# A change to a kernel

A Trainium2 kernel in Tile for eight cores. Each change is traced through the code before it is run; then its result is given, and at the end why.

## The inputs

From the reference program:

~~~python
kernel_name = 'mk_vit_tower_d1_tok_img512_r4_0fbce1'
~~~

The reference program's inputs, by name, type and shape, before any split over the cores:

~~~text
x: bfloat16 [16, 128, 60, 108]
L0_tok_W: bfloat16 [128, 6272]
L0_tok_b: bfloat16 [128]
L0_attn_qkv_w: bfloat16 [384, 128]
L0_attn_qkv_b: bfloat16 [384]
L0_attn_out_w: bfloat16 [128, 128]
L0_attn_out_b: bfloat16 [128]
L0_ffn_ln1_g: bfloat16 [128]
L0_ffn_ln1_b: bfloat16 [128]
L0_ffn_Wq: bfloat16 [128, 128]
L0_ffn_bq: bfloat16 [128]
L0_ffn_Wk: bfloat16 [128, 128]
L0_ffn_bk: bfloat16 [128]
L0_ffn_Wv: bfloat16 [128, 128]
L0_ffn_bv: bfloat16 [128]
L0_ffn_Wo: bfloat16 [128, 128]
L0_ffn_bo: bfloat16 [128]
L0_ffn_gate_W: bfloat16 [128, 8]
L0_ffn_gate_b: bfloat16 [8]
L0_ffn_W1: bfloat16 [8, 128, 512]
L0_ffn_b1: bfloat16 [8, 512]
L0_ffn_W2: bfloat16 [8, 512, 128]
L0_ffn_b2: bfloat16 [8, 128]
~~~

## The kernel

This version passes the check below. Lines that stand in the diff are not repeated here, as marked.

~~~python
import numpy as np
import concourse.bass as bass
import concourse.tile as tile
from concourse import mybir
from concourse.masks import make_identity
F32 = mybir.dt.float32
BF16 = mybir.dt.bfloat16
F16 = mybir.dt.float16
ALU = mybir.AluOpType
ACTF = mybir.ActivationFunctionType
AX = mybir.AxisListType
T = 720
H = 8
# ... lines 14 to 20 stand in the diff
    inv = (1.0 / 10000.0 ** (np.arange(0, 16, 2, dtype=np.float32) / np.float32(16))).astype(np.float32)
    pos = np.zeros(T, np.float32)
    for c in range(4):
        pos[c * 128:(c + 1) * 128] = (c // 2) * 256 + np.arange(128) * 2 + c % 2
# ... lines 25 to 37 stand in the diff
        nc.vector.tensor_copy(self.idh[:], self.idf[:])
        self.neghalf = cp.tile([128, NCH], F32, name="neghalf")
        nc.vector.memset(self.neghalf[:], -0.5)
        self.ones0 = cp.tile([128, 128], BF16, name="ones0")
        nc.vector.memset(self.ones0[:], 0.0)
        nc.vector.memset(self.ones0[0:1, :], 1.0)
        self.x_sb = [self.big.tile([128, 60, 108], BF16, name=f"x{b}", tag=f"x{b}") for b in range(2)]
        self.wraw = self.big.tile([128, 6272], BF16, name="wraw", tag="bigA0")
        W, x = ins["L0_tok_W"], ins["x"]
        for lo, hi in ((0, 2096), (2096, 4192), (4192, 6272)):
            nc.sync.dma_start(out=self.wraw[:, lo:hi], in_=W[:, lo:hi])
        for lo, hi in ((0, 32), (32, 60)):
            nc.sync.dma_start(out=self.x_sb[0][:, lo:hi, :], in_=x[0, :, lo:hi, :])
        rows = cp.tile([40, 128], BF16, name="rows")
        nc.vector.memset(rows[:], 0.0)
        q = nc.scalar
        self.rows = rows
        self.qkvw = qkvw = cp.tile([128, 4, 128], BF16, name="qkvw")
        q.dma_start(out=qkvw[:, 0:3, :], in_=ins["L0_attn_qkv_w"][:, :].rearrange("(a p) c -> p a c", p=128))
        q.dma_start(out=qkvw[:, 3, :], in_=ins["L0_attn_out_w"][:, :])
        q.dma_start(out=rows[32:33, :], in_=ins["L0_tok_b"][:].unsqueeze(0))
        q.dma_start(out=rows[33:35, :], in_=ins["L0_attn_qkv_b"][0:256].rearrange("(a p) -> a p", p=128))
        q.dma_start(out=rows[35:36, :], in_=ins["L0_ffn_bq"][:].unsqueeze(0))
        q.dma_start(out=rows[36:37, :], in_=ins["L0_ffn_ln1_g"][:].unsqueeze(0))
        q.dma_start(out=rows[37:38, :], in_=ins["L0_ffn_ln1_b"][:].unsqueeze(0))
        cosd, sind = _rope_tables()
        sel = np.zeros((128, 8, 128), np.float16)
        sel[np.arange(8), np.arange(8), :] = 1.0
        hmd = np.tile(np.kron(np.eye(4), np.ones((16, 1))), (2, 1))
        self.tab = cp.tile([128, 2 * T + 12], F32, name="tab")
        nc.sync.dma_start(out=self.tab[:], in_=nc.inline_tensor(np.concatenate([cosd, sind, hmd, np.tile(np.arange(8, 0, -1), (128, 1))], 1).astype(np.float32), name="rope_tab")[:, :])
        self.cos, self.sin, self.hm = self.tab[:, 0:T], self.tab[:, T:2 * T], self.tab[:, 2 * T:2 * T + 4]
        self.w8 = self.tab[:, 2 * T + 4:2 * T + 12]
        for lo, hi in ((0, 32), (32, 60)):
            nc.sync.dma_start(out=self.x_sb[1][:, lo:hi, :], in_=x[1, :, lo:hi, :])
        brow = cp.tile([128, 5, 128], BF16, name="brow")
        nc.vector.memset(brow[:], 0.0)
        q.dma_start(out=brow[0:1, 0, :], in_=ins["L0_attn_qkv_b"][256:384].unsqueeze(0))
        q.dma_start(out=brow[0:1, 1, :], in_=ins["L0_attn_out_b"][:].unsqueeze(0))
        q.dma_start(out=brow[0:1, 2, :], in_=ins["L0_ffn_bv"][:].unsqueeze(0))
        q.dma_start(out=brow[0:1, 3, :], in_=ins["L0_ffn_bo"][:].unsqueeze(0))
        q.dma_start(out=brow[0:1, 4, 0:8], in_=ins["L0_ffn_gate_b"][:].unsqueeze(0))
        self.brow = brow
        w2 = cp.tile([128, 4, 128], BF16, name="w2nd")
        for i, n in enumerate(("Wq", "Wk", "Wv", "Wo")):
            nc.sync.dma_start(out=w2[:, i, :], in_=ins["L0_ffn_" + n][:, :])
        self.w2 = w2
        self.gateW = cp.tile([128, 8], BF16, name="gateW")
        nc.sync.dma_start(out=self.gateW[:], in_=ins["L0_ffn_gate_W"][:, :])
        self.b2p = cp.tile([128, 128], BF16, name="b2p")
        nc.vector.memset(self.b2p[:], 0.0)
        nc.sync.dma_start(out=self.b2p[0:8, :], in_=ins["L0_ffn_b2"][:, :])
        self.W1 = cp.tile([128, 8, 512], BF16, name="W1")
        self.W2 = cp.tile([128, 4, 8, 128], BF16, name="W2")
        self.sel = cp.tile([128, 8, 128], F16, name="sel")
        nc.sync.dma_start(out=self.sel[:], in_=nc.inline_tensor(sel, name="expert_sel")[:, :, :])
        self.b1p = cp.tile([128, 512], BF16, name="b1p")
        nc.gpsimd.memset(self.b1p[:], 0.0)
        nc.sync.dma_start(out=self.b1p[0:8, :], in_=ins["L0_ffn_b1"][:, :])
        nc.sync.dma_start(out=self.W1[:], in_=ins["L0_ffn_W1"][:, :, :].rearrange("e p f -> p e f"))
        for j in range(4):
            nc.sync.dma_start(out=self.W2[:, j], in_=ins["L0_ffn_W2"][:, j * 128:(j + 1) * 128, :].rearrange("e p d -> p e d"))
        self.wT = self.big.tile([128, 49, 128], BF16, name="wTok")
        self.vA = [[cp.tile([128, NCH, H, 17], F16, name=f"vA{b}{l}") for l in range(2)] for b in range(2)]
        self.mpad = [cp.tile([128, NCH, 128], F16, name=f"mpad{b}") for b in range(2)]
        self.mv = [[cp.tile([128, NCH, 2], F32, name=f"mv{b}{l}") for l in range(3)] for b in range(2)]
        self.mine = cp.tile([128, 2, NCH, 128], BF16, name="mine")
        for b in range(2):
            nc.gpsimd.memset(self.mine[:, b, 5, :], 0.0)
            for l in range(2):
                nc.gpsimd.memset(self.vA[b][l][:], 1.0)
            nc.gpsimd.memset(self.mpad[b][:], 0.0)
            for l in range(3):
                nc.gpsimd.memset(self.mv[b][l][:], 1.0)
    def setup2(self):
        nc, ins, cp, rows, qkvw = self.nc, self.ins, self.const, self.rows, self.qkvw
        ps = self.ms([128, 40], BF16)
# ... lines 115 to 126 stand in the diff
            s = src.rearrange("p (g r f) -> p g r f", r=2, f=4)
            nc.vector.tensor_scalar(d[:, :, 0, :], s[:, :, 1, :], -1.0, None, ALU.mult)
            nc.vector.tensor_copy(d[:, :, 1, :], s[:, :, 0, :])
        rot(wT[:, 4, :], wT[:, 0, :])
        rot(wT[:, 5, :], wT[:, 1, :])
        rot(rI[:, :], self.idb[:, :])
        self.wT1 = wT
        qb = cp.tile([128, 2], BF16, name="qb16")
        nc.vector.tensor_scalar(qb[:, 0:1], self.cols[:, 33:34], 0.25, None, ALU.mult)
        nc.vector.tensor_copy(qb[:, 1:2], self.cols[:, 34:35])
        ps = self.ms([128, 2], F32)
        nc.tensor.matmul(ps[:, :], lhsT=rI[:, :], rhs=qb[:, :], start=True, stop=True)
# ... lines 139 to 179 stand in the diff
        else:
            self.nc.vector.tensor_copy(out, in_)
    def tok_w(self, g):
        nc = self.nc
        v = self.wraw[:].rearrange("p (c k) -> p k c", k=49)
        ps = self.ms([128, 7, 128], BF16)
        for i in range(7):
# ... lines 187 to 192 stand in the diff
        self.h0T[b] = h0T
# ... lines 194 to 200 stand in the diff
            for i, kk in enumerate(order):
                if b == 0 and hf == 0 and i % 7 == 0:
                    if i == 0:
                        self.tok_w(gs[0])
                    if i < 42:
                        self.tok_w(gs[i // 7 + 1])
                    else:
                        self.setup2()
                kh, kw = divmod(kk, 7)
                lo = max(10 * hf, 1 if kh < 3 else 0)
                hi = min(10 * hf + 9, (62 - kh) // 3)
                wl = 1 if kw < 3 else 0
                wh = min(35, (110 - kw) // 3)
                nh, nw = hi - lo + 1, wh - wl + 1
                r0, c0 = 3 * lo + kh - 3, 3 * wl + kw - 3
                rhs = self.x_sb[b][:, r0:r0 + 3 * (nh - 1) + 1:3, c0:c0 + 3 * (nw - 1) + 1:3]
# ... lines 217 to 223 stand in the diff
                if two:
                    i = i.rearrange("p (t c) -> p t c", c=2)
                if b == 0:
                    nc.scalar.activation(dst, i, ACTF.Identity, bias=self.cols[:, 32:33])
                else:
                    nc.vector.tensor_scalar(dst, i, self.cols[:, 32:33], None, ALU.add)
# ... lines 230 to 247 stand in the diff
            nc.tensor.transpose(ps[0:CH[c], i, :], self.h0T[b][:, c * 128:c * 128 + CH[c]], self.idf[:])
        h0 = self.h0[b]
        if g < 2:
            self.copy(h0[:, 2 * g:2 * g + 2, :], ps[:])
        else:
            self.copy(h0[:, 4, :], ps[:, 0, :])
            self.copy(h0[0:80, 5, :], ps[0:80, 1, :])
        yield from self.front(b, 0, g, h0)
    def front(self, b, l, g, src):
        nc = self.nc
        mv = self.mv[b][l]
        cs = [2 * g, 2 * g + 1]
        q0, nq = GQ[g]
        sl = slice(q0, q0 + nq)
        st = self.work.tile([128, 2, 6], F32, name="bnst", tag="bnst")
        for i, c in enumerate(cs):
            nc.vector.bn_stats(st[0:CH[c], i, :], src[0:CH[c], c, :])
            nc.vector.bn_aggr(mv[0:CH[c], c, :], st[0:CH[c], i, :])
        ve = self.work.tile([128, 2], F32, name="ve", tag="ve")
        nc.vector.tensor_scalar(ve[:], mv[:, 2 * g:2 * g + 2, 1], 1e-5, None, ALU.add)
        rs = self.work.tile([128, 2], F32, name="rs", tag="rs")
        nc.gpsimd.tensor_tensor(out=rs[:], in0=ve[:], in1=self.neghalf[:, 0:2], op=ALU.pow)
        if l == 1:
            a = self.x2[b]
            aa = [a[:, c, :] for c in cs]
        else:
            a = self.work.tile([128, 2, 128], F16, name="a", tag="a", bufs=3)
            aa = [a[:, i, :] for i in range(2)]
# ... lines 276 to 282 stand in the diff
            nc.tensor.transpose(ps[:, i * 128:i * 128 + n], aa[i][0:n, :], self.idh[0:n, 0:n])
# ... lines 284 to 294 stand in the diff
            yield from self.qk2(b, g, aT, sl, nq)
        w, bi = (self.wT1[:, 2, :], 0) if l == 0 else (self.w2[:, 2, :], 2)
        vA = self.vA[b][l]
        ps = self.ms([128, 2, 128], F32)
        for i, c in enumerate(cs):
            n = CH[c]
            nc.tensor.matmul(ps[0:n, i, :], lhsT=aT[:, i * 128:i * 128 + n], rhs=w, start=(i == 0), stop=False, skip_group_check=True)
            nc.tensor.matmul(ps[0:n, i, :], lhsT=self.ones0[:, 0:n], rhs=self.brow[:, bi, :], start=False, stop=True, skip_group_check=True)
        pv = ps[:].rearrange("p c (h d) -> p c h d", h=H)
        if g < 2:
            self.copy(vA[:, 2 * g:2 * g + 2, :, 0:16], pv)
# ... lines 306 to 313 stand in the diff
            if self.boot:
                self.nc.scalar.activation(kM[:, j, sl], k[:, 0:nq], ACTF.Copy, scale=self.hm[:, j:j + 1])
            elif j < 3:
                self.nc.vector.tensor_scalar(kM[:, j, sl], k[:, 0:nq], self.hm[:, j:j + 1], None, ALU.mult)
            else:
                self.nc.gpsimd.tensor_scalar(kM[:, j, sl], k[:, 0:nq], self.hm[:, j:j + 1], 1.0, ALU.mult, ALU.mult)
    def qk1(self, b, g, aT, sl, nq):
        nc = self.nc
        for qk in (1, 0):
            p = self.ms([128, 2, 256], F32)
            nc.tensor.matmul(p[:, 0, 0:nq], lhsT=self.wT1[:, qk, :], rhs=aT[:, 0:nq], start=True, stop=True, skip_group_check=True)
            nc.tensor.matmul(p[:, 1, 0:nq], lhsT=self.wT1[:, 4 + qk, :], rhs=aT[:, 0:nq], start=False, stop=True, skip_group_check=True)
            u = self.work.tile([128, 256], F32, name="ru", tag="ru")
# ... lines 327 to 339 stand in the diff
        nc.tensor.matmul(p[:, 0, 0:nq], lhsT=self.w2[:, 1, :], rhs=aT[:, 0:nq], start=True, stop=True, skip_group_check=True)
# ... lines 341 to 360 stand in the diff
                            p = slice(64 * t, 64 * t + 64)
# ... lines 362 to 373 stand in the diff
            avl[0] = [self.psa.tile([128, 2, H, 17], F32, name=f"av{t}", tag=f"av{t}") for t in range(2)]
        av = avl[0]
        n = CH[kc]
        nqc = [128, nq - 128]
        for t in range(2):
            for r in range(2):
                h = 4 * t + 2 * hg + r
                for qc in range(2):
                    o = r * nq + qc * 128
                    for u in range(2):
                        p = slice(64 * u, min(n, 64 * u + 64))
                        nc.tensor.matmul(av[u][0:nqc[qc], qc, h, :], lhsT=E[p, t, o:o + nqc[qc]], rhs=vA[p, kc, h, :],
                                         start=(kc == 0 and h == 0 and qc == 0), stop=(kc == NCH - 1), skip_group_check=True, tile_position=(64 * u, 0))
        if kc < NCH - 1 or hg == 0:
            return
        R = self.work.tile([128, 2, H], F32, name="R", tag="R")
        ac = self.work.tile([128, 2, H, 17], F32, name="ac", tag="ac")
        at = self.work.tile([128, 2, 128], F16, name="at", tag="at", bufs=3)
        groups = [(128, slice(0, 2))] if nq == 256 else [(128, slice(0, 1)), (80, slice(1, 2))]
# ... lines 393 to 402 stand in the diff
        wo, bi, res, dst = (self.wT1[:, 3, :], 1, self.h0[b], self.h1[b]) if l == 0 else (self.w2[:, 3, :], 3, self.x2[b], self.y[b])
        pt = self.ms([128, 256], F16)
        for qc in range(2):
# ... lines 406 to 412 stand in the diff
            nc.tensor.matmul(po[0:n, qc, :], lhsT=aT[:, qc * 128:qc * 128 + n], rhs=wo, start=(qc == 0), stop=False, skip_group_check=True)
            nc.tensor.matmul(po[0:n, qc, :], lhsT=self.ones0[:, 0:n], rhs=self.brow[:, bi, :], start=False, stop=True, skip_group_check=True)
        for n, s in groups:
# ... lines 416 to 425 stand in the diff
        sl = slice(q0, q0 + nq)
# ... lines 427 to 436 stand in the diff
            nc.tensor.matmul(lg[0:n, i, :], lhsT=self.ones0[:, 0:n], rhs=self.brow[:, 4, 0:8], start=False, stop=True, skip_group_check=True)
        ls = work.tile([128, 2, 8], F32, name="ls", tag="ls")
        if g < 2:
            nc.vector.tensor_copy(ls[:], lg[:])
        else:
            nc.vector.memset(ls[:], 0.0)
            nc.vector.tensor_copy(ls[:, 0, :], lg[:, 0, :])
            nc.vector.tensor_copy(ls[0:80, 1, :], lg[0:80, 1, :])
        def bc(v):
            return v.unsqueeze(2).to_broadcast([128, 2, 8])
        mx = work.tile([128, 2], F32, name="mx", tag="mx")
        nc.vector.tensor_reduce(mx[:], ls[:], axis=AX.X, op=ALU.max)
        d = work.tile([128, 2, 8], F32, name="gd", tag="gd")
        nc.vector.tensor_tensor(out=d[:], in0=ls[:], in1=bc(mx[:]), op=ALU.subtract)
        ex = work.tile([128, 2, 8], F32, name="ex", tag="ex")
        nc.scalar.activation(ex[:], d[:], ACTF.Exp)
        eq = work.tile([128, 2, 8], F32, name="eq", tag="eq")
        nc.vector.tensor_scalar(eq[:], d[:], 0.0, None, ALU.is_ge)
        nc.vector.tensor_tensor(out=eq[:], in0=eq[:], in1=self.w8.unsqueeze(1).to_broadcast([128, 2, 8]), op=ALU.mult)
        me = work.tile([128, 2], F32, name="me", tag="me")
        nc.vector.tensor_reduce(me[:], eq[:], axis=AX.X, op=ALU.max)
        oh = work.tile([128, 2, 8], F32, name="oh", tag="oh")
        nc.vector.tensor_tensor(out=oh[:], in0=eq[:], in1=bc(me[:]), op=ALU.is_equal)
        mp = self.mpad[b][:, 2 * g:2 * g + 2, :]
        nc.vector.tensor_copy(mp[:, :, 0:8], oh[:])
        gs = work.tile([128, 2], F32, name="gs", tag="gs")
        nc.vector.tensor_reduce(gs[:], ex[:], axis=AX.X, op=ALU.add)
        gw = work.tile([128, 2], F32, name="gw", tag="gw")
# ... lines 465 to 526 stand in the diff
        nc.vector.scalar_tensor_tensor(out, th, 1.0, x, ALU.add, ALU.mult)
    def gather(self):
        nc, tc = self.nc, self.tc
        every = self.big.tile([128, 8, 2 * NCH * 128], BF16, name="every", tag="x0")
        with tc.collective(replica_groups=[list(range(8))], shared_outs=[every[:]], sems=1) as cc:
            (recv,) = cc.sems
            cc.remote_dma_broadcast_einops(every[:], self.mine[:].rearrange("p b c d -> p (b c d)"), remote_sem=recv, repeat="R p f -> S p R f")
            cc.wait_inc(recv, 16, acquire=[every[:]])
        out = self.outs[0]
        ev = every[:].rearrange("p r (b f) -> p (r b) f", b=2)
        for g in range(2):
            eng = nc.sync if g == 0 else nc.scalar
            eng.dma_start(out=out[:, g * 256:g * 256 + 256, :].rearrange("r (p c) d -> p r (c d)", c=2), in_=ev[:, :, g * 256:g * 256 + 256])
        nc.sync.dma_start(out=out[:, 512:640, :].rearrange("r p d -> p r d"), in_=ev[:, :, 512:640])
# ... lines 541 to 548 stand in the diff
            tc.tile_pool(name="big", bufs=1) as self.big,
            tc.tile_pool(name="one", bufs=1) as self.one,
            tc.tile_pool(name="work", bufs=2) as self.work,
            tc.tile_pool(name="epool", bufs=7) as self.epool,
            tc.tile_pool(name="pss", bufs=2, space=bass.MemoryType.PSUM) as self.pss,
            tc.tile_pool(name="psa", bufs=1, space=bass.MemoryType.PSUM) as self.psa,
            tc.tile_pool(name="psc", bufs=1, space=bass.MemoryType.PSUM) as self.psc,
            tc.tile_pool(name="psm", bufs=1, space=bass.MemoryType.PSUM) as self.psm,
        ):
            def both(shape, dt, nm):
                return [self.one.tile(shape, dt, name=f"{nm}{b}", tag=f"{nm}{b}") for b in range(2)]
            self.h0 = both([128, NCH, 128], F32, "h0")
            self.h1 = both([128, NCH, 128], F32, "h1")
            self.y = both([128, NCH, 128], F32, "y")
            self.x2 = both([128, NCH, 128], F16, "x2")
            self.tT = both([128, T], F16, "tT")
            qs = [both([128, T], F16, f"q{l}") for l in range(2)]
            k1 = both([128, 4, T], F16, "kM")
            self.q = [[qs[l][b] for l in range(2)] for b in range(2)]
            with tc.manual_schedule(engines={mybir.EngineType.PE}):
                self.setup()
# ... lines 570 to 592 stand in the diff
~~~

## The check

Each version is built for the chip and then run in the instruction-level simulator with its race detector on. The run must end, and the outputs must be finite and agree with the reference within bounds. A version can fail by a data race, a semaphore race, a deadlock, NaN or inf, wrong values, a read of memory that it has not written, or a refusal by the build. The simulator fills memory that was never written with NaN and refuses most reads of bytes that still belong to an earlier tile. Tile gives a tile its slot at its first write; tiles of one tag take their slots in the order in which the code first writes them, while other ready work may be reordered; a deadlock over slots is found when the kernel is built. The race detector takes semaphore waits and drains, with what follows from them, as order. Queue order serves between TensorE's matmuls and transposes, except in the row-tile case below; on another engine it does not order a compute instruction's write after an earlier compute instruction's read, whatever the distance. It also counts as data races, when nothing orders them, two engines on one PSUM bank and 32-partition quadrant, reads included; two matmuls from different row tiles of one tiling mode into one bank and quadrant; and two Pool instructions in which different Q7 cores both read or both write the same 16 partitions, the cores being counted from each operand's start partition. A wait on an engine's compute instruction covers its earlier compute instructions. Most reads of SBUF or PSUM bytes last written under another tensor's name are refused, padding included.

## Change 1, to the kernel above

~~~diff
--- before.py
+++ after.py
@@ -14,7 +14,9 @@
 NCH = 6
 CH = [128, 128, 128, 128, 128, 80]
 GQ = [(0, 256), (256, 256), (512, 208)]
-WAIT = None
+HOLD = "hold"
+INF = float("inf")
+SEM = 0.17
 def input_shard_spec():
     return {"x": (("core_a", "core_b", "hbm"), None, None, None)}
 def _rope_tables():
@@ -25,13 +27,127 @@
     pos[512:] = np.arange(512, 720)
     ang = pos[None, :] * inv[:, None]
     return np.tile(np.cos(ang), (16, 1)).astype(np.float32), np.tile(np.sin(ang), (16, 1)).astype(np.float32)
+class Engine:
+    def __init__(self, kern, real, name):
+        self._kern, self._real, self._name = kern, real, name
+    def __getattr__(self, fn):
+        real, kern, name = getattr(self._real, fn), self._kern, self._name
+        def call(*a, **k):
+            kern.account(name, fn, a, k)
+            return real(*a, **k)
+        return call
+class Engines:
+    def __init__(self, kern, nc):
+        self._nc = nc
+        for n in ("tensor", "vector", "scalar", "gpsimd"):
+            setattr(self, n, Engine(kern, getattr(nc, n), n))
+    def __getattr__(self, n):
+        return getattr(self._nc, n)
+class Chain:
+    def __init__(self, gen, want=None, light=False):
+        self.gen, self.ready, self.held, self.started, self.light = gen, 0.0, None, False, light
+        self.key, self.bank = want if want else (None, False)
 class Kern:
     def __init__(self, tc, ins, outs):
-        self.tc, self.nc, self.ins, self.outs = tc, tc.nc, ins, outs
+        self.tc, self.nc, self.ins, self.outs = tc, Engines(self, tc.nc), ins, outs
+        self.t = dict(tensor=0.0, vector=0.0, scalar=0.0, gpsimd=0.0)
+        self.now, self.on = 0.0, "tensor"
+        self.banks = dict(sc=[0.0, 0.0], ms=[0.0], cv=[0.0])
+        self.tags, self.held, self.avfree = ["sc"], None, 0.0
+    def account(self, eng, fn, a, k):
+        if "dma" in fn:
+            return
+        out = k.get("out", a[0] if a else None)
+        n = 1
+        for d in out.shape[1:]:
+            n *= d
+        if eng == "tensor":
+            c = (n / 2000 + 0.014) / 2 if k.get("tile_position") else n / 2000 + 0.008
+        elif eng == "scalar":
+            c = n * 0.000833 + 0.1
+        elif eng == "gpsimd":
+            c = n * 0.33 if k.get("op") == ALU.pow else n * 0.0026 + 0.1
+        else:
+            w = 6 if fn == "reciprocal" else 1
+            if fn == "bn_stats":
+                n = 128
+            if fn == "tensor_reduce":
+                n = 16
+            c = n * 0.00104 * w + 0.07
+        if eng == self.on:
+            start = max(self.t[eng], self.now if eng != "tensor" else 0)
+        else:
+            start = max(self.t[eng], self.now + SEM)
+        self.t[eng] = self.now = start + c
+        self.on = eng
+    def mark(self, key):
+        self.done[key] = self.now + SEM
+    def rel(self):
+        if self.held:
+            tag, i = self.held
+            self.banks[tag][i] = self.now + SEM
+            self.held = None
+    def bank_time(self):
+        return min(min(self.banks[t]) for t in self.tags)
+    def step(self, ch):
+        self.now, self.on, self.held = self.t["tensor"], "tensor", ch.held
+        ch.started = True
+        try:
+            want = next(ch.gen)
+        except StopIteration:
+            self.rel()
+            (self.hi if ch in self.hi else self.lo).remove(ch)
+            return
+        if want is HOLD:
+            ch.held, self.held = self.held, None
+            ch.ready, ch.key, ch.bank = 0.0, None, False
+            return
+        self.rel()
+        ch.held, ch.ready = None, self.now + SEM
+        ch.key, ch.bank = want
+    def pick(self):
+        now, nxt, live = self.t["tensor"] + 0.02, INF, 0
+        if self.pend:
+            first, ready, fn = self.pend[0]
+            r = max(ready, self.avfree if first else 0.0)
+            if r <= now:
+                return fn, 0
+            nxt = min(nxt, r)
+        for ch in self.hi + self.lo[:self.width]:
+            if not ch.started and not ch.light and live >= 3:
+                continue
+            live += ch.started and not ch.light
+            r = ch.ready
+            if ch.key is not None:
+                if ch.key not in self.done:
+                    continue
+                r = max(r, self.done[ch.key])
+            if ch.bank:
+                r = max(r, self.bank_time())
+            if r <= now:
+                return ch, 0
+            nxt = min(nxt, r)
+        return None, nxt
+    def fill(self, until):
+        while self.t["tensor"] < until:
+            ch, nxt = self.pick()
+            if isinstance(ch, Chain):
+                self.step(ch)
+            elif ch is not None:
+                self.pend.pop(0)
+                self.now, self.on = self.t["tensor"], "tensor"
+                ch()
+            else:
+                assert min(nxt, until) < INF
+                self.t["tensor"] = min(max(nxt, self.t["tensor"]), until)
+    def need(self, key):
+        while key not in self.done:
+            self.fill(self.t["tensor"] + 0.1)
+        self.fill(self.done[key])
     def setup(self):
         nc, ins, cp = self.nc, self.ins, self.const
         self.idf = cp.tile([128, 128], F32, name="idf")
-        make_identity(nc, self.idf[:])
+        make_identity(self.tc.nc, self.idf[:])
         self.idb = cp.tile([128, 128], BF16, name="idb")
         self.idh = cp.tile([128, 128], F16, name="idh")
         nc.vector.tensor_copy(self.idb[:], self.idf[:])
@@ -115,12 +231,14 @@
         nc.tensor.transpose(ps[:, :], rows[:, :], self.idb[0:40, 0:40])
         self.cols = cp.tile([128, 40], F32, name="cols")
         nc.vector.tensor_copy(self.cols[:], ps[:])
+        self.rel()
         ps = self.ms([128, 4, 128], BF16)
         for i in range(4):
             nc.tensor.transpose(ps[:, i, :], qkvw[:, i, :], self.idb[:])
         wT = cp.tile([128, 6, 128], BF16, name="wT1")
         nc.vector.tensor_scalar(wT[:, 0, :], ps[:, 0, :], 0.25, None, ALU.mult)
         nc.vector.tensor_copy(wT[:, 1:4, :], ps[:, 1:4, :])
+        self.rel()
         rI = cp.tile([128, 128], BF16, name="rI")
         def rot(dst, src):
             d = dst.rearrange("p (g r f) -> p g r f", r=2, f=4)
@@ -139,41 +257,14 @@
         self.qkb = cp.tile([128, 4], F32, name="qkb")
         nc.vector.tensor_copy(self.qkb[:, 0:2], qb[:, :])
         nc.vector.tensor_copy(self.qkb[:, 2:4], ps[:, :])
+        self.rel()
     def ms(self, shape, dt):
-        if self.boot:
-            return self.pss.tile(shape, dt, name="msb", tag="sc")
-        return self.psm.tile(shape, dt, name="ms", tag="ms")
-    def tick(self, budget):
-        live, steps = 0, 0
-        for ent in list(self.hi):
-            if ent[1] is None and live >= 3:
-                continue
-            if ent[1]:
-                ent[1] -= 1
-            elif steps < self.maxsteps:
-                try:
-                    ent[1] = next(ent[0])
-                    steps += ent[1] is not None
-                except StopIteration:
-                    self.hi.remove(ent)
-                    steps += 1
-                    continue
-            live += ent[1] is not None
-        self.credit = min(self.credit + budget, budget)
-        skip = 0
-        while self.credit > 0 and skip < min(len(self.lo), self.width):
-            try:
-                r = next(self.lo[skip])
-                if r is WAIT:
-                    skip += 1
-                else:
-                    self.credit -= r
-            except StopIteration:
-                self.lo.pop(skip)
-    def need(self, key, budget=0.8):
-        while key not in self.done:
-            assert self.hi or self.lo, key
-            self.tick(budget)
+        tag = min(self.tags, key=lambda t: min(self.banks[t]))
+        i = self.banks[tag].index(min(self.banks[tag]))
+        self.t["tensor"] = max(self.t["tensor"], self.banks[tag][i])
+        self.banks[tag][i] = INF
+        self.held = (tag, i)
+        return dict(sc=self.pss, ms=self.psm, cv=self.psc)[tag].tile(shape, dt, name="m" + tag, tag=tag)
     def copy(self, out, in_):
         if self.boot:
             self.nc.scalar.copy(out, in_)
@@ -187,6 +278,7 @@
             nc.tensor.transpose(ps[:, i, :], v[:, g * 7 + i, :], self.idb[:])
         eng = nc.scalar.copy if g % 2 == 0 else nc.vector.tensor_copy
         eng(self.wT[:, g * 7:(g + 1) * 7, :], ps[:])
+        self.rel()
     def conv(self, b):
         nc = self.nc
         h0T = self.one.tile([128, T], F32, name="h0T", tag=f"h0T{b}")
@@ -194,7 +286,12 @@
         gs = [3, 0, 1, 2, 4, 5, 6]
         order = [24] + [g * 7 + i for g in gs for i in range(7) if g * 7 + i != 24]
         for hf in range(2):
+            if b == 1:
+                yield None, False
+                yield ("cvfree", hf), False
+                self.banks["cv"][0] = INF
             if b == 0 and hf == 1:
+                self.avfree = INF
                 ps = self.psa.tile([128, 10, 36], F32, name="cv0", tag="av0")
             else:
                 ps = self.psc.tile([128, 10, 36], F32, name="cv", tag="cv")
@@ -217,7 +314,7 @@
                 nc.tensor.matmul(ps[:, lo - 10 * hf:hi + 1 - 10 * hf, wl:wh + 1], lhsT=self.wT[:, kk, :], rhs=rhs,
                                  start=(i == 0), stop=(i == 48))
                 if i < 48:
-                    yield 0.153
+                    yield HOLD
             flat = ps[:].rearrange("p a b -> p (a b)")
             def evac(dst, lo, hi, two):
                 i = flat[:, lo:hi]
@@ -230,18 +327,22 @@
             g1 = h0T[:, 256:512].rearrange("p (c t) -> p t c", c=2)
             if hf == 0:
                 evac(h0T[:, 0:256].rearrange("p (c t) -> p t c", c=2), 0, 256, True)
-                self.done.add(("h0T", b, 0))
+                self.mark(("h0T", b, 0))
                 evac(g1[:, 0:52, :], 256, 360, True)
             else:
                 evac(g1[:, 52:128, :], 0, 152, True)
                 evac(h0T[:, 512:720], 152, 360, False)
-                self.done.update({("h0T", b, 1), ("h0T", b, 2)})
-            yield 0.153 if b == 0 else 2.0
+                self.mark(("h0T", b, 1))
+                self.mark(("h0T", b, 2))
+            if (b, hf) == (0, 1):
+                self.avfree = self.now + SEM
+            else:
+                self.mark(("cvfree", b + hf))
+        if b == 1:
+            self.banks["cv"][0] = self.now + SEM
+            self.tags = ["ms", "cv"]
     def front0(self, b, g):
         nc = self.nc
-        while ("h0T", b, g) not in self.done:
-            yield None
-        yield 1
         ps = self.ms([128, 2, 128], F32)
         for i in range(2):
             c = 2 * g + i
@@ -276,7 +377,7 @@
         for i, c in enumerate(cs):
             n = CH[c]
             nc.vector.tensor_scalar(aa[i][0:n, :], src[0:n, c, :], mv[0:n, c, 0:1], rs[0:n, i:i + 1], ALU.subtract, ALU.mult)
-        yield 3
+        yield None, True
         ps = self.ms([128, 256], F16)
         for i, c in enumerate(cs):
             n = CH[c]
@@ -284,11 +385,11 @@
         if l == 2:
             aT = self.tT[b]
             nc.vector.tensor_scalar(aT[:, sl], ps[:, 0:nq], self.cols[:, 36:37], self.cols[:, 37:38], ALU.mult, ALU.add)
-            self.done.add(("front", b, l, g))
+            self.mark(("front", b, l, g))
             return
         aT = self.work.tile([128, 256], F16, name="aT", tag="aT", bufs=3)
         self.copy(aT[:, 0:nq], ps[:, 0:nq])
-        yield 0
+        yield None, True
         if l == 0:
             yield from self.qk1(b, g, aT, sl, nq)
         else:
@@ -306,8 +407,7 @@
         else:
             self.copy(vA[:, 4, :, 0:16], pv[:, 0])
             self.copy(vA[0:80, 5, :, 0:16], pv[0:80, 1])
-        yield 1
-        self.done.add(("front", b, l, g))
+        self.mark(("front", b, l, g))
     def masks(self, b, l, k, sl, nq):
         kM = self.kM[b][l]
         for j in range(4):
@@ -327,13 +427,15 @@
             w = self.work.tile([128, 256], F32, name="rw", tag="rw")
             nc.vector.scalar_tensor_tensor(u[:, 0:nq], p[:, 0, 0:nq], self.qkb[:, qk:qk + 1], self.cos[:, sl], ALU.add, ALU.mult)
             nc.vector.scalar_tensor_tensor(w[:, 0:nq], p[:, 1, 0:nq], self.qkb[:, 2 + qk:3 + qk], self.sin[:, sl], ALU.add, ALU.mult)
+            self.rel()
             if qk == 0:
                 nc.gpsimd.tensor_tensor(out=self.q[b][0][:, sl], in0=u[:, 0:nq], in1=w[:, 0:nq], op=ALU.add)
             else:
                 k = self.work.tile([128, 256], F16, name="k", tag="k")
                 (nc.gpsimd if self.boot else nc.vector).tensor_tensor(out=k[:, 0:nq], in0=u[:, 0:nq], in1=w[:, 0:nq], op=ALU.add)
                 self.masks(b, 0, k, sl, nq)
-            yield 0
+            self.now, self.on = self.t["tensor"], "tensor"
+            yield None, True
     def qk2(self, b, g, aT, sl, nq):
         nc = self.nc
         p = self.ms([128, 2, 256], F32)
@@ -341,20 +443,27 @@
         nc.tensor.matmul(p[:, 1, 0:nq], lhsT=self.w2[:, 0, :], rhs=aT[:, 0:nq], start=False, stop=True, skip_group_check=True)
         k = self.work.tile([128, 256], F16, name="k", tag="k")
         nc.vector.tensor_copy(k[:, 0:nq], p[:, 0, 0:nq])
+        nc.vector.tensor_scalar(self.q[b][1][:, sl], p[:, 1, 0:nq], self.cols[:, 35:36], 0.25, ALU.add, ALU.mult)
+        self.rel()
         self.masks(b, 1, k, sl, nq)
-        nc.vector.tensor_scalar(self.q[b][1][:, sl], p[:, 1, 0:nq], self.cols[:, 35:36], 0.25, ALU.add, ALU.mult)
-        yield 0
+        self.now, self.on = self.t["tensor"], "tensor"
+        yield None, True
     def attn(self, b, l):
         nc = self.nc
         q, kM, vA = self.q[b][l], self.kM[b][l], self.vA[b][l]
         for g, (q0, nq) in enumerate(GQ):
             self.need(("front", b, l, g))
-            self.boot, self.maxsteps = False, 1
+            if self.boot:
+                self.boot, self.tags = False, ["ms"]
             av = [None]
             for kc in range(NCH):
                 self.need(("front", b, l, kc // 2))
                 n = CH[kc]
                 for hg in range(2):
+                    while len(self.pend) > 5:
+                        self.fill(self.t["tensor"] + 0.05)
+                    self.fill(min(self.banks["sc"]))
+                    slot = self.banks["sc"].index(min(self.banks["sc"]))
                     sc = self.pss.tile([128, 2, 512], F32, name="sc", tag="sc")
                     for r in range(2):
                         for t in range(2):
@@ -362,12 +471,11 @@
                             nc.tensor.matmul(sc[0:n, t, r * nq:r * nq + nq], lhsT=kM[p, 2 * hg + r, kc * 128:kc * 128 + n], rhs=q[p, q0:q0 + nq],
                                              start=(r == 0), stop=True, skip_group_check=True, tile_position=(64 * t, 0))
                     E = self.epool.tile([128, 2, 512], BF16, name="E", tag="E")
+                    self.now, self.on = self.t["tensor"], "tensor"
                     nc.scalar.activation(E[0:n, :, 0:2 * nq], sc[0:n, :, 0:2 * nq], ACTF.Exp)
-                    self.pend.append((kc + hg == 0, lambda E=E, kc=kc, hg=hg, g=g, nq=nq, av=av: self.av(b, l, g, nq, kc, hg, E, vA, av)))
-                    for _ in range(2):
-                        if len(self.pend) > (4 if self.pend[0][0] else 2):
-                            self.pend.pop(0)[1]()
-                    self.tick(self.budget)
+                    self.banks["sc"][slot] = self.now + SEM
+                    self.pend.append((kc + hg == 0, self.now + SEM,
+                                      lambda E=E, kc=kc, hg=hg, g=g, nq=nq, av=av: self.av(b, l, g, nq, kc, hg, E, vA, av)))
     def av(self, b, l, g, nq, kc, hg, E, vA, avl):
         nc = self.nc
         if avl[0] is None:
@@ -393,10 +501,13 @@
         for n, s in groups:
             nc.vector.tensor_copy(ac[0:n, s], av[0][0:n, s])
             nc.vector.tensor_tensor(out=ac[0:n, s], in0=av[1][0:n, s], in1=ac[0:n, s], op=ALU.add)
+        self.avfree = self.now + SEM
+        for n, s in groups:
             nc.vector.reciprocal(R[0:n, s, :], ac[0:n, s, :, 16])
             nc.vector.tensor_tensor(out=at[0:n, s, :].rearrange("p c (h d) -> p c h d", h=H), in0=ac[0:n, s, :, 0:16],
                                     in1=R[0:n, s, :].unsqueeze(3).to_broadcast([n, s.stop - s.start, H, 16]), op=ALU.mult)
-        self.hi.append([self.post(b, l, g, nq, at, groups), 1])
+        self.hi.append(Chain(self.post(b, l, g, nq, at, groups), (None, True)))
+        self.hi[-1].ready = self.now + SEM
     def post(self, b, l, g, nq, at, groups):
         nc = self.nc
         nqc = [128, nq - 128]
@@ -406,7 +517,7 @@
             nc.tensor.transpose(pt[:, qc * 128:qc * 128 + nqc[qc]], at[0:nqc[qc], qc, :], self.idh[0:nqc[qc], 0:nqc[qc]])
         aT = self.work.tile([128, 256], F16, name="atT", tag="atT", bufs=3)
         nc.vector.tensor_copy(aT[:, 0:nq], pt[:, 0:nq])
-        yield 0
+        yield None, True
         po = self.ms([128, 2, 128], F32)
         for qc in range(2):
             n = nqc[qc]
@@ -416,10 +527,6 @@
             d = slice(2 * g + s.start, 2 * g + s.stop)
             nc.vector.tensor_tensor(out=dst[0:n, d, :], in0=po[0:n, s, :], in1=res[0:n, d, :], op=ALU.add)
         yield from self.front(b, l + 1, g, dst)
-    def mo(self, shape, dt):
-        if self.tail:
-            return self.pss.tile(shape, dt, name="mot", tag="sc")
-        return self.psc.tile(shape, dt, name="mo", tag="cv")
     def moe(self, b, g):
         nc = self.nc
         q0, nq = GQ[g]
@@ -427,10 +534,7 @@
         cs = [2 * g, 2 * g + 1]
         tT, acc = self.tT[b], self.y[b]
         work = self.work
-        while ("front", b, 2, g) not in self.done:
-            yield WAIT
-        yield WAIT
-        lg = self.mo([128, 2, 8], F32)
+        lg = self.ms([128, 2, 8], F32)
         for i, c in enumerate(cs):
             n = CH[c]
             nc.tensor.matmul(lg[0:n, i, :], lhsT=tT[:, c * 128:c * 128 + n], rhs=self.gateW[:], start=(i == 0), stop=False, skip_group_check=True)
@@ -465,62 +569,59 @@
         nc.vector.reciprocal(gw[:], gs[:])
         m = work.tile([128, 2, 8], F32, name="m", tag="m", bufs=3)
         nc.vector.scalar_tensor_tensor(m[:], oh[:], 0.5, bc(gw[:]), ALU.mult, ALU.mult)
-        yield WAIT
-        yield WAIT
-        yield WAIT
-        pt = self.mo([128, 256], F16)
+        yield None, True
+        pt = self.ms([128, 256], F16)
         for i, c in enumerate(cs):
             n = CH[c]
             nc.tensor.transpose(pt[:, i * 128:i * 128 + n], mp[0:n, i, :], self.idh[0:n, 0:n])
         ohT = work.tile([128, 256], F16, name="ohT", tag="ohT", bufs=3)
         nc.vector.tensor_copy(ohT[:, 0:nq], pt[:, 0:nq])
-        yield WAIT
         tM = work.tile([128, 8, 256], F16, name="tM", tag="tM")
         for e in range(0, 8, 2):
-            yield WAIT
-            ps = self.mo([128, 2, 256], F32)
+            yield None, True
+            ps = self.ms([128, 2, 256], F32)
             for i in range(2):
                 nc.tensor.matmul(ps[:, i, 0:nq], lhsT=self.sel[:, e + i, :], rhs=ohT[:, 0:nq], start=(i == 0), stop=True, skip_group_check=True)
             nc.vector.tensor_tensor(out=tM[:, e:e + 2, 0:nq], in0=ps[:, :, 0:nq], in1=tT[:, sl].unsqueeze(1).to_broadcast([128, 2, nq]), op=ALU.mult)
-        yield WAIT
-        ps = self.mo([128, 2, 128], F32)
+        yield None, True
+        ps = self.ms([128, 2, 128], F32)
         for i, c in enumerate(cs):
             n = CH[c]
             nc.tensor.matmul(ps[0:n, i, :], lhsT=ohT[:, i * 128:i * 128 + n], rhs=self.b2p[:], start=(i == 0), stop=True, skip_group_check=True)
         for i, c in enumerate(cs):
             n = CH[c]
             nc.vector.scalar_tensor_tensor(acc[0:n, c, :], ps[0:n, i, :], gw[0:n, i:i + 1], self.h1[b][0:n, c, :], ALU.mult, ALU.add)
-        yield WAIT
+        yield None, True
         hid = work.tile([128, 4, 256], BF16, name="hid", tag="hid")
         for jp in range(2):
-            ps = self.mo([128, 2, 256], F32)
+            ps = self.ms([128, 2, 256], F32)
             for jj in range(2):
                 j = 2 * jp + jj
                 for e in range(9):
                     w, r = (self.W1[:, e, j * 128:(j + 1) * 128], tM[:, e, 0:nq]) if e < 8 else (self.b1p[:, j * 128:(j + 1) * 128], ohT[:, 0:nq])
                     nc.tensor.matmul(ps[:, jj, 0:nq], lhsT=w, rhs=r, start=(jj == 0 and e == 0), stop=(e == 8), skip_group_check=True)
-                    yield 0.13
+                    yield HOLD
             self.gelu(hid[:, 2 * jp:2 * jp + 2, 0:nq], ps[:, :, 0:nq], nq)
-            yield WAIT
-        yield WAIT
+            yield None, True
         for i, c in enumerate(cs):
             n = CH[c]
             for hf in range(2):
-                ps = self.mo([128, 4, 128], F32)
+                ps = self.ms([128, 4, 128], F32)
                 for j in range(4):
                     nc.tensor.matmul(ps[0:n].rearrange("p e d -> p (e d)"), lhsT=hid[:, j, i * 128:i * 128 + n],
                                      rhs=self.W2[:, j, 4 * hf:4 * hf + 4, :].rearrange("p e d -> p (e d)"), start=(j == 0), stop=(j == 3))
-                    yield 0.25
+                    yield HOLD
                 for e in range(4):
                     o = self.mine[0:n, b, c, :] if hf == 1 and e == 3 else acc[0:n, c, :]
                     nc.vector.scalar_tensor_tensor(o, ps[0:n, e, :], m[0:n, i, 4 * hf + e:4 * hf + e + 1], acc[0:n, c, :], ALU.mult, ALU.add)
-                yield WAIT
-        self.done.add(("moe", b, g))
+                yield None, True
+        self.mark(("moe", b, g))
     def gelu(self, out, ps, nq):
         nc = self.nc
         c = 0.044715
         x, sq, th = (self.work.tile([128, 2, 256], F32, name=n, tag=n)[:, :, 0:nq] for n in ("gx", "gq", "gt"))
         nc.vector.tensor_copy(x, ps)
+        self.rel()
         nc.gpsimd.tensor_tensor(out=sq, in0=x, in1=x, op=ALU.mult)
         nc.vector.scalar_tensor_tensor(sq, sq, 1.0 / c, x, ALU.add, ALU.mult)
         nc.scalar.activation(th, sq, ACTF.Tanh, scale=float(np.sqrt(2.0 / np.pi) * c))
@@ -541,8 +642,8 @@
         nc.scalar.dma_start(out=out[:, 640:720, :].rearrange("r p d -> p r d"), in_=ev[0:80, :, 640:768])
     def run(self):
         tc, nc = self.tc, self.nc
-        self.hi, self.lo, self.done, self.pend = [], [], set(), []
-        self.budget, self.boot, self.maxsteps, self.credit, self.tail, self.width = 0.45, True, 6, 0.0, False, 1
+        self.hi, self.lo, self.done, self.pend = [], [], {}, []
+        self.boot, self.width = True, 2
         self.h0T = [None, None]
         with (
             tc.tile_pool(name="const", bufs=1) as self.const,
@@ -570,23 +671,20 @@
                 k2 = self.big.tile([128, 2, 4, T], F16, name="kM2", tag="bigA0")
                 self.kM = [[k1[b], k2[:, b]] for b in range(2)]
                 for b in range(2):
-                    self.lo.append(self.conv(b))
+                    self.lo.append(Chain(self.conv(b)))
                     for g in range(3):
-                        self.hi.append([self.front0(b, g), None])
+                        self.hi.append(Chain(self.front0(b, g), (("h0T", b, g), True)))
                 self.attn(0, 0)
-                self.lo += [self.moe(0, g) for g in range(3)]
+                self.lo += [Chain(self.moe(0, g), (("front", 0, 2, g), True)) for g in range(3)]
                 self.attn(0, 1)
                 self.attn(1, 0)
-                self.lo += [self.moe(1, g) for g in range(3)]
+                self.lo += [Chain(self.moe(1, g), (("front", 1, 2, g), True)) for g in range(3)]
                 self.attn(1, 1)
                 while self.pend:
-                    self.pend.pop(0)[1]()
-                    self.tick(0.5)
-                for g in range(3):
-                    self.need(("front", 1, 2, g))
-                self.tail, self.width = True, 2
+                    self.fill(self.t["tensor"] + 0.1)
+                self.tags = ["sc", "ms", "cv"]
                 while self.lo:
-                    self.tick(1.0)
+                    self.fill(self.t["tensor"] + 0.1)
                 self.gather()
 def kernel(tc, ins, outs):
     Kern(tc, ins, outs).run()
~~~

### Trace

1. Hunks in order.
 - `HOLD`, `INF`, `SEM` replace `WAIT`.
 - `Engine`/`Engines` wrap the four compute engines; `account` keeps a modelled clock.
 - `Chain`, `step`, `pick`, `fill`, `need` replace `tick`.
 - `make_identity` gets the raw `self.tc.nc`.
 - `setup2` and `tok_w` gain `rel()`.
 - `ms` picks a tag from `self.tags` over pools pss/psm/psc (tags sc, ms, cv) and marks a bank INF.
 - `conv` waits on `cvfree` and sets `avfree`, using tags cv and av0.
 - `front`, `qk1`, `qk2` and `post` yield `None, True`; `qk2` writes q before the masks.
 - `attn` bounds `pend` at 5 and uses tags sc and E.
 - `av` splits its loop.
 - `moe` drops `mo` for `ms` and yields `HOLD` inside accumulations.
 - `run` wraps generators in `Chain`, with width 2.

2. Does the proxy alter an instruction? `call` accounts, then does `return real(*a, **k)` with the same arguments. Every destination printed is a sliced view or `out=`, and `account` reads only `out.shape`. DMA names return early, and `sync` goes through `Engines.__getattr__`. `self.t` and `self.banks` exist before `setup`, and `self.done = {}` comes first in `run`. The proxy alters no instruction.

3. Any stale names? `WAIT`, `mo`, `tick`, `credit`, `tail` and `maxsteps` have no use left in the hunks, and `need` callers pass one argument. Closed.

4. PSUM room. pss is `[128, 2, 512]` F32, 4096 bytes or 2 banks, times 2 bufs: 4. av0 and av1: 2. cv: 1. ms: 1. Total 8. The largest new tile through `ms` is `[128, 2, 256]` F32, 2048 bytes, which is one bank, so tag sizes do not grow.

5. Can two tiles of a one-slot tag be open together in PE order? PE order is the code's order, so this would be a slot cycle.
 - `ms` sets `self.banks[tag][i] = INF`. On `HOLD`, `step` moves `held` into `ch.held`, so the bank stays INF; on any other yield, `rel()` frees it.
 - A chain with `bank=True` is picked only if `bank_time()` is at most now.
 - `front0`, `post` and `moe` start with bank True. In `front`, `yield None, True` precedes the transpose tile, each `qk1` tile, the `qk2` tile and the vA tile. In `moe` it precedes `pt`, each `ps` of the e loop, the b2 tile, both jp tiles and each hf tile.
 - First trip: jp=0 takes ms; 18 `HOLD`s follow with the bank INF; `gelu` copies out and `rel()` frees it.
 - Middle trip: jp=1 is guarded by the yield after `gelu`.
 - Last: hf=1 of the second chunk ends with a yield, then StopIteration.
 No unguarded `ms` allocation appears in a `front0`, `post` or `moe` chain. `tok_w` and `setup2` call `ms` unguarded, during conv(0) hf 0 with tags `["sc"]`; nobody HOLDs an sc bank then, and each call is followed by `rel()`.

6. Tag cv. conv(0) hf 0 takes it outside `ms`, while tags is `["sc"]`, and marks `("cvfree", 0)` after evacuating. conv(1) hf 0 waits on `("cvfree", 0)`. At its end `mark(("cvfree", b + hf))` gives 1, which hf 1 awaits. Only after hf 1 does `self.tags = ["ms", "cv"]` admit cv to others. If conv(1) ended during boot, the later `["ms"]` would merely give up the bank.

7. Tag av0. conv(0) hf 1 follows hf 0 with no yield in between and sets `avfree = INF` before its tile; no attention can precede it, since h0T chunk 0 was marked in that same step. The first `av` has `first` True, so `r = max(ready, avfree)` is INF until `self.avfree = self.now + SEM` after the last evacuation. The later av pair is allocated when the next group's first entry pops. `pend` is FIFO, so the preceding group's last `av`, with its copies, is already emitted.

8. E slots. The loop leaves `pend` at 5 or fewer, then one E is added: six live of `bufs=7`. Before sc step n is emitted, the av matmuls of step n-6 are on PE, so the E of n-7 has been consumed. Closed with one spare.

9. Starvation. Can conv(0) be locked out by the `live >= 3` test? That test applies only to chains not started, and conv(0) is picked first, as every other chain lacks its key or comes later. conv(1) sits in `lo[:2]`, and removals only move chains forward. An INF bank belongs to a started chain whose own `ready` is 0.0, so it runs on. `fill` moves the clock to the next ready time, at most to `until`, when nothing is ready, and the assertion holds because `until` is finite; `min(self.banks["sc"])` is finite because sc is held by no chain while attention runs.

10. Work slots, more open now. `a` and `aT` have bufs=3. Could a fourth chain be emitted ahead of three holders? hi lists front0(1,*) before posts, so a late front0 can start beside live posts. For batch 1, chunks 1 and 2 become ready together, and chunk 0 a whole half-conv (49 matmuls) earlier; a post comes once per 12 score steps. Three holders are plausible. A fourth would also have to get its PE reads out before any holder's last read. Earlier chains in hi are taken first, and l=1 fronts write `x2` rather than `a`. Not excluded by construction, but no trip traced reaches it. In `moe`, `gw`, `tM` and `hid` have two slots, and width 2 admits two moe chains.

11. Read before write by emission order? Attention needs `("front", b, l, g)` for its queries and `kc // 2` for its keys; the marks now fall after the vA copies. `post` at l=0 reads h0 written by front0 of the same g. `moe` waits on `("front", b, 2, g)`, after tT, y and h1 are emitted. The `qk2` reorder touches disjoint outputs, and `rel()` comes after both PSUM reads. In `av`, both adds precede the reciprocals per group, with the same values. k2 on tag bigA0 is first written by l=1 masks, after all `tok_w` reads of `wraw`.

12. Tail: tags `["sc", "ms", "cv"]`, four slots, at most two held. If a moe chain keeps one sc slot open, the next sc tile takes the free slot as its reader ends. Semaphores are left to the framework, and the gather's `recv` is untouched. Row tiles still have separate banks: `sc[:, t]` and `av[u]`.

13. Forecast: the riskiest new access is a chain's `ms` tile being written while a held accumulation is open on the same one-slot tag. The INF mark, together with `r = max(r, self.bank_time())`, closes it. The work-slot crowding of step 10 leaves a small chance of a slot deadlock. The arithmetic is unchanged, so the version is expected to pass.

Verdict before the run: it passes the check (chance of passing: 80 in 100).

### Result

The version passed the check.

## Why change 1 passed

A near version deadlocked:

~~~text
concourse.bass_interp.DeadlockException: Deadlock detected!
Tile every_5561 (needed by I-5563, InstRemoteDMABroadcastHostgenTriggerAnt from kernel.py::631) is waiting for a slot of tag 'x0' of pool 'big' (bufs=1); all of that tag's slots are held by x0_153.
Tile av0_491 (needed by I-493, InstMatmult from kernel.py::37) is waiting for a slot of tag 'av0' (without tag= or offset=, a tile's tag is its name) of pool 'psa' (bufs=1); all of that tag's slots are held by cv0_376.
If the tiles on a line above must be live at the same time, raise bufs= for their tag or give some of them another tag.
[cut]
~~~

From that version to this one:

~~~diff
--- before.py
+++ after.py
@@ -292,4 +292,5 @@
                 self.banks["cv"][0] = INF
             if b == 0 and hf == 1:
+                self.avfree = INF
                 ps = self.psa.tile([128, 10, 36], F32, name="cv0", tag="av0")
             else:
@@ -461,5 +462,5 @@
                 for hg in range(2):
                     while len(self.pend) > 5:
-                        self.fill(max(self.t["tensor"], self.pend[0][1], self.avfree if self.pend[0][0] else 0.0) + 0.01)
+                        self.fill(self.t["tensor"] + 0.05)
                     self.fill(min(self.banks["sc"]))
                     slot = self.banks["sc"].index(min(self.banks["sc"]))
~~~

The place most easily broken is the single slot of tag `av0`, shared by conv(0)'s second half, `self.psa.tile([128, 10, 36], F32, name="cv0", tag="av0")`, and the attention accumulators. The half-conv yields `HOLD` between its matmuls, so other work can enter the hand-ordered PE stream while `cv0` is still accumulating. If an attention `av` matmul is emitted there, it waits for a slot that only later PE instructions can release.

`self.avfree = INF` closes this. `pick` computes `max(ready, self.avfree if first else 0.0)`, so the first `av` of a group stays unpicked until the end of that half sets `self.avfree = self.now + SEM`.

The near version lacked that line, and the message names the pair: `av0_491` waits for tag `av0`, held by `cv0_376`. The `every_5561` line, waiting on `x0_153`, is likely a consequence: `x_sb[0]` still has conv(0) reads queued behind the stuck matmul.

The other differing line is the loop over `len(self.pend) > 5`: its old form filled up to a time containing `self.avfree`. The rule, one slot per tag with the holder's release behind the waiter in PE order, comes from the code and the message.

On a chip. No chip run of this version is shown, and a pass in the simulator leaves that open.

The trace in hindsight. The forecast was right. Step 7 decided it: it names `avfree = INF` and the `r = max(ready, avfree)` test that keep `av` out of the half-conv.

Step 6's aside, that if conv(1) ended during boot `["ms"]` "would merely give up the bank", holds as a conditional. conv(1) sets `self.tags = ["ms", "cv"]`, and the boot switch would then overwrite it; that would be harmless.

Step 9 rests on `until` being finite, true of the new 0.05 increment. Step 10's doubt about a fourth holder of `a` or `aT` is settled for this build by the pass. Step 9 is loose in saying that an INF bank's chain always has `ready` 0.0: between conv(1)'s halves bank cv stays INF while the chain waits on `("cvfree", 1)`. That key is already marked with a finite time and cv is not yet in `self.tags`, so the conclusion of the step stands.

To carry over. When a scheduler is rewritten to interleave generators on a hand-ordered PE stream, check for every one-slot PSUM tag that a held accumulation blocks each other allocator of that tag, including those that bypass the common allocator.
